# First-layer LayerNorm scheduling: statistics split from sums, all four opening roots on GpSimd, earlier normalisation of batches 2 and 3

A Trainium2 kernel in raw Bass, reviewed for correctness before it was run.

## The reference

~~~python
import numpy as np
import jax
import jax.numpy as jnp
def _softmax(x, axis=-1):
    return jax.nn.softmax(x, axis=axis)
def _gelu(x):
    return jax.nn.gelu(x, approximate=True)
def _silu(x):
    return jax.nn.silu(x)
def _sigmoid(x):
    return jax.nn.sigmoid(x)
def _layernorm(x, axis=-1, eps=1e-05):
    m = jnp.mean(x, axis=axis, keepdims=True)
    v = jnp.var(x, axis=axis, keepdims=True)
    return (x - m) / jnp.sqrt(v + eps)
def _scatter_add(tgt, idx, src, axis=0):
    return tgt.at[idx].add(src)
def _segment_sum(src, seg, n):
    return jax.ops.segment_sum(src, seg, n)
kernel_name = 'mk_adaln_d2_jaxref_r8_f9ac0c'
def setup_inputs(seed: int=0):
    np.random.seed(seed)
    _w = jnp.asarray
    def _L0_attn_setup():
        import jax, jax.numpy as jnp
        import numpy as np
        D_MODEL = 128
        D_K = 128
        LN_EPS = 1e-05
        key = jax.random.key(seed)
        k1, k2, k3 = jax.random.split(key, 3)
        B, N = (4, 1024)
        J = jax.random.normal(k1, (B, N, D_MODEL), dtype=jnp.float32)
        s = 1.0 / np.sqrt(D_MODEL)
        W_Q = jax.random.uniform(k2, (D_K, D_MODEL), jnp.float32, -s, s)
        W_K = jax.random.uniform(k3, (D_K, D_MODEL), jnp.float32, -s, s)
        gamma = jnp.ones((D_MODEL,), jnp.float32)
        beta = jnp.zeros((D_MODEL,), jnp.float32)
        return {'J': J, 'W_Q': W_Q, 'W_K': W_K, 'gamma': gamma, 'beta': beta}
    _L0_attn_in = _L0_attn_setup()
    def _L0_ffn_setup():
        import jax, jax.numpy as jnp
        import numpy as np
        NUM_EXPERTS = 8
        TOP_K = 2
        D = 128
        H = 4 * D
        B, S = (4, 256)
        key = jax.random.key(seed)
        ks = jax.random.split(key, 8)
        s = 0.02
        return {'x': jax.random.normal(ks[0], (B, S, D), dtype=jnp.float32), 'gate_w': jax.random.normal(ks[1], (NUM_EXPERTS, D), dtype=jnp.float32) * s, 'gate_b': jnp.zeros((NUM_EXPERTS,), dtype=jnp.float32), 'w1': jax.random.normal(ks[2], (NUM_EXPERTS, D, H), dtype=jnp.float32) * s, 'b1': jnp.zeros((NUM_EXPERTS, H), dtype=jnp.float32), 'w2': jax.random.normal(ks[3], (NUM_EXPERTS, H, D), dtype=jnp.float32) * s, 'b2': jnp.zeros((NUM_EXPERTS, D), dtype=jnp.float32)}
    _L0_ffn_in = _L0_ffn_setup()
    _L0_c = _w((lambda *s: np.random.randn(*s).astype(np.float32) * 0.05)(4, 128))
    _L0_wmod = _w((lambda *s: np.random.randn(*s).astype(np.float32) * 0.05)(128, 6 * 128) * 128 ** (-0.5))
    def _L1_attn_setup():
        import jax, jax.numpy as jnp
        import numpy as np
        HEADS = 16
        DIM_HEAD = 64
        ANCHORS = 64
        DIM = 128
        INNER = HEADS * DIM_HEAD
        SCALE = DIM_HEAD ** (-0.5)
        key = jax.random.key(seed)
        ks = jax.random.split(key, 5)
        b, n = (8, 512)
        x = jax.random.normal(ks[0], (b, n, DIM), dtype=jnp.float32)
        W_emb = jax.random.normal(ks[1], (2 * INNER, DIM), dtype=jnp.float32) * DIM ** (-0.5)
        W_anchor = jax.random.normal(ks[2], (ANCHORS, DIM_HEAD), dtype=jnp.float32) * DIM_HEAD ** (-0.5)
        W_out = jax.random.normal(ks[3], (DIM, INNER), dtype=jnp.float32) * INNER ** (-0.5)
        b_out = jnp.zeros((DIM,), dtype=jnp.float32)
        return {'x': x, 'W_emb': W_emb, 'W_anchor': W_anchor, 'W_out': W_out, 'b_out': b_out}
    _L1_attn_in = _L1_attn_setup()
    def _L1_ffn_setup():
        import jax, jax.numpy as jnp
        import numpy as np
        D_IN, D_HID = (128, 512)
        def _ternary(key, shape):
            return jax.random.randint(key, shape, -1, 2).astype(jnp.float32)
        def _tlin(x, w, s):
            return jnp.einsum('bsi,oi->bso', x, w) * s
        key = jax.random.key(seed)
        ks = jax.random.split(key, 12)
        inv = lambda fan: 1.0 / np.sqrt(fan).astype(np.float32)
        return {'x': jax.random.normal(ks[0], (4, 256, D_IN), dtype=jnp.float32), 'w1_w': _ternary(ks[1], (D_HID, D_IN)), 'w1_s': jax.random.uniform(ks[2], (D_HID,), dtype=jnp.float32) * inv(D_IN), 'w2_w': _ternary(ks[3], (D_HID, D_IN)), 'w2_s': jax.random.uniform(ks[4], (D_HID,), dtype=jnp.float32) * inv(D_IN), 'h1_w': _ternary(ks[5], (D_HID, D_HID)), 'h1_s': jax.random.uniform(ks[6], (D_HID,), dtype=jnp.float32) * inv(D_HID), 'h2_w': _ternary(ks[7], (D_HID, D_HID)), 'h2_s': jax.random.uniform(ks[8], (D_HID,), dtype=jnp.float32) * inv(D_HID), 'w3_w': _ternary(ks[9], (D_IN, D_HID)), 'w3_s': jax.random.uniform(ks[10], (D_IN,), dtype=jnp.float32) * inv(D_HID)}
    _L1_ffn_in = _L1_ffn_setup()
    _L1_c = _w((lambda *s: np.random.randn(*s).astype(np.float32) * 0.05)(4, 128))
    _L1_wmod = _w((lambda *s: np.random.randn(*s).astype(np.float32) * 0.05)(128, 6 * 128) * 128 ** (-0.5))
    _d = {'L0_attn_J': _L0_attn_in['J'], 'L0_attn_W_Q': _L0_attn_in['W_Q'], 'L0_attn_W_K': _L0_attn_in['W_K'], 'L0_attn_gamma': _L0_attn_in['gamma'], 'L0_attn_beta': _L0_attn_in['beta'], 'L0_ffn_gate_w': _L0_ffn_in['gate_w'], 'L0_ffn_gate_b': _L0_ffn_in['gate_b'], 'L0_ffn_w1': _L0_ffn_in['w1'], 'L0_ffn_b1': _L0_ffn_in['b1'], 'L0_ffn_w2': _L0_ffn_in['w2'], 'L0_ffn_b2': _L0_ffn_in['b2'], 'L0_c': _L0_c, 'L0_wmod': _L0_wmod, 'L1_attn_W_emb': _L1_attn_in['W_emb'], 'L1_attn_W_anchor': _L1_attn_in['W_anchor'], 'L1_attn_W_out': _L1_attn_in['W_out'], 'L1_attn_b_out': _L1_attn_in['b_out'], 'L1_ffn_w1_w': _L1_ffn_in['w1_w'], 'L1_ffn_w1_s': _L1_ffn_in['w1_s'], 'L1_ffn_w2_w': _L1_ffn_in['w2_w'], 'L1_ffn_w2_s': _L1_ffn_in['w2_s'], 'L1_ffn_h1_w': _L1_ffn_in['h1_w'], 'L1_ffn_h1_s': _L1_ffn_in['h1_s'], 'L1_ffn_h2_w': _L1_ffn_in['h2_w'], 'L1_ffn_h2_s': _L1_ffn_in['h2_s'], 'L1_ffn_w3_w': _L1_ffn_in['w3_w'], 'L1_ffn_w3_s': _L1_ffn_in['w3_s'], 'L1_c': _L1_c, 'L1_wmod': _L1_wmod}
    _x0 = _d['L0_attn_J']
    _d['L0_attn_J'] = jax.random.normal(jax.random.fold_in(jax.random.key(seed), 1), (4, 1024, 128), dtype=_x0.dtype)
    del _x0
    return _d
def reference(L0_attn_J, L0_attn_W_Q, L0_attn_W_K, L0_attn_gamma, L0_attn_beta, L0_ffn_gate_w, L0_ffn_gate_b, L0_ffn_w1, L0_ffn_b1, L0_ffn_w2, L0_ffn_b2, L0_c, L0_wmod, L1_attn_W_emb, L1_attn_W_anchor, L1_attn_W_out, L1_attn_b_out, L1_ffn_w1_w, L1_ffn_w1_s, L1_ffn_w2_w, L1_ffn_w2_s, L1_ffn_h1_w, L1_ffn_h1_s, L1_ffn_h2_w, L1_ffn_h2_s, L1_ffn_w3_w, L1_ffn_w3_s, L1_c, L1_wmod):
    def _L0_attn_ref(J, W_Q, W_K, gamma, beta):
        import jax, jax.numpy as jnp
        import numpy as np
        D_MODEL = 128
        D_K = 128
        LN_EPS = 1e-05
        Q = jnp.einsum('bnd,kd->bnk', J, W_Q)
        K = jnp.einsum('bnd,kd->bnk', J, W_K)
        M = jnp.einsum('bnk,bnd->bkd', K, J)
        J_new = jnp.einsum('bnk,bkd->bnd', Q, M) / jnp.sqrt(jnp.float32(D_K)) + J
        mu = jnp.mean(J_new, axis=-1, keepdims=True)
        var = jnp.mean(jnp.square(J_new - mu), axis=-1, keepdims=True)
        return (J_new - mu) * jax.lax.rsqrt(var + LN_EPS) * gamma + beta
    def _L0_ffn_ref(x, gate_w, gate_b, w1, b1, w2, b2):
        import jax, jax.numpy as jnp
        import numpy as np
        NUM_EXPERTS = 8
        TOP_K = 2
        D = 128
        H = 4 * D
        B, S = (4, 256)
        orig_shape = x.shape
        xf = x.reshape(-1, orig_shape[-1])
        gates = xf @ gate_w.T + gate_b
        weights, indices = jax.lax.top_k(gates, TOP_K)
        weights = jax.nn.softmax(weights, axis=-1)
        out = jnp.zeros_like(xf)
        for e in range(NUM_EXPERTS):
            w_e = jnp.sum(weights * (indices == e), axis=-1, keepdims=True)
            h = jax.nn.gelu(xf @ w1[e] + b1[e], approximate=False)
            out = out + w_e * (h @ w2[e] + b2[e])
        return out.reshape(orig_shape)
    def _L1_attn_ref(x, W_emb, W_anchor, W_out, b_out):
        import jax, jax.numpy as jnp
        import numpy as np
        HEADS = 16
        DIM_HEAD = 64
        ANCHORS = 64
        DIM = 128
        INNER = HEADS * DIM_HEAD
        SCALE = DIM_HEAD ** (-0.5)
        b, n, _ = x.shape
        emb = x @ W_emb.T
        qk, v = jnp.split(emb, 2, axis=-1)
        qk = qk.reshape(b, n, HEADS, DIM_HEAD).transpose(0, 2, 1, 3)
        v = v.reshape(b, n, HEADS, DIM_HEAD).transpose(0, 2, 1, 3)
        anchor_B = qk @ W_anchor.T * SCALE
        attn = jax.nn.softmax(anchor_B, axis=-1)
        s = jnp.sum(attn, axis=-2)
        recip = s ** (-1.0)
        recip = jnp.where(jnp.isinf(recip), 0.0, recip)
        out = jnp.einsum('bhna,bhnd->bhad', attn, v)
        out = recip[..., None] * out
        out = jnp.einsum('bhna,bhad->bhnd', attn, out)
        out = out.transpose(0, 2, 1, 3).reshape(b, n, INNER)
        return out @ W_out.T + b_out
    def _L1_ffn_ref(x, w1_w, w1_s, w2_w, w2_s, h1_w, h1_s, h2_w, h2_s, w3_w, w3_s):
        import jax, jax.numpy as jnp
        import numpy as np
        D_IN, D_HID = (128, 512)
        def _ternary(key, shape):
            return jax.random.randint(key, shape, -1, 2).astype(jnp.float32)
        def _tlin(x, w, s):
            return jnp.einsum('bsi,oi->bso', x, w) * s
        h = jax.nn.silu(_tlin(x, w1_w, w1_s)) * _tlin(x, w2_w, w2_s)
        h = jax.nn.gelu(_tlin(h, h1_w, h1_s), approximate=False)
        h = jax.nn.gelu(_tlin(h, h2_w, h2_s), approximate=False)
        return _tlin(h, w3_w, w3_s)
    x = L0_attn_J
    mod = (_silu(L0_c) @ L0_wmod).reshape(L0_c.shape[0], 6, 1, -1)
    sa, ca, ga, sb, cb, gb = (mod[:, 0], mod[:, 1], mod[:, 2], mod[:, 3], mod[:, 4], mod[:, 5])
    ga = (2 * (ga >= 0) - 1) * jnp.maximum(jnp.abs(ga), 0.25)
    gb = (2 * (gb >= 0) - 1) * jnp.maximum(jnp.abs(gb), 0.25)
    h = _layernorm(x, axis=-1) * (1 + ca) + sa
    x = x + ga * _L0_attn_ref(h, L0_attn_W_Q, L0_attn_W_K, L0_attn_gamma, L0_attn_beta)
    h = _layernorm(x, axis=-1) * (1 + cb) + sb
    x = x + gb * _L0_ffn_ref(h, L0_ffn_gate_w, L0_ffn_gate_b, L0_ffn_w1, L0_ffn_b1, L0_ffn_w2, L0_ffn_b2)
    mod = (_silu(L1_c) @ L1_wmod).reshape(L1_c.shape[0], 6, 1, -1)
    sa, ca, ga, sb, cb, gb = (mod[:, 0], mod[:, 1], mod[:, 2], mod[:, 3], mod[:, 4], mod[:, 5])
    ga = (2 * (ga >= 0) - 1) * jnp.maximum(jnp.abs(ga), 0.25)
    gb = (2 * (gb >= 0) - 1) * jnp.maximum(jnp.abs(gb), 0.25)
    h = _layernorm(x, axis=-1) * (1 + ca) + sa
    x = x + ga * _L1_attn_ref(h, L1_attn_W_emb, L1_attn_W_anchor, L1_attn_W_out, L1_attn_b_out)
    h = _layernorm(x, axis=-1) * (1 + cb) + sb
    x = x + gb * _L1_ffn_ref(h, L1_ffn_w1_w, L1_ffn_w1_s, L1_ffn_w2_w, L1_ffn_w2_s, L1_ffn_h1_w, L1_ffn_h1_s, L1_ffn_h2_w, L1_ffn_h2_s, L1_ffn_w3_w, L1_ffn_w3_s)
    return x
_drawn_inputs = setup_inputs
def setup_inputs(seed=0):
    import zlib
    import numpy as np
    out = dict(_drawn_inputs(seed))
    spreads = {'L0_attn_gamma': (1.0, 0.2),
     'L0_attn_beta': (0.0, 0.1),
     'L0_ffn_gate_b': (0.0, 0.1),
     'L0_ffn_b1': (0.0, 0.1),
     'L0_ffn_b2': (0.0, 0.1),
     'L1_attn_b_out': (0.0, 0.1)}
    factors = {}
    for name, (base, spread) in spreads.items():
        noise = np.random.default_rng([zlib.crc32(name.encode()), seed]).standard_normal(out[name].shape)
        drawn = base * np.exp(spread * noise) if base else spread * noise
        out[name] = jnp.asarray(drawn.astype(out[name].dtype))
    for name, factor in factors.items():
        out[name] = (out[name] * factor).astype(out[name].dtype)
    return out
~~~

## The kernel before

This version passed the check below.

Parts that the change does not touch are left out, as marked.

~~~python
import itertools
from contextlib import ExitStack
import concourse.bass as bass
from concourse import mybir
ALU = mybir.AluOpType
ACT = mybir.ActivationFunctionType
F32 = mybir.dt.float32
F32R = mybir.dt.float32r
I32 = mybir.dt.int32
U32 = mybir.dt.uint32
X = mybir.AxisListType.X
B, N, D = 4, 1024, 128
T = N // 128
G, GT = 2, 4
GW = GT * 128
E, HC = 8, 4
H, DH, A = 16, 64, 64
AC = H * A // 128
EPS = 1e-5
ACT_HI = (0, 2)
TOP_K = 2
REGION = B * N + GW
HW = GW // 2
WIDE, HALVES = B * N * TOP_K // GW, E - 1
NT = WIDE + HALVES
TILE_ORDER = [16, 0, 1, 17, 2, 3, 4, 18, 5, 6, 7, 19, 8, 9, 10, 20, 11, 12, 13, 21, 14, 15, 22]
DUMMY = E * REGION
LATE_LOADS = 10
REST_FROM = 4
NCOL = 9
C1A0, SA0, C1B0, SB0, GA1, GABO, C1B1, SB1, GBS3 = range(NCOL)
NROW = 5
R_GG, R_GBETA, R_GB0, R_C1A1, R_SA1 = range(NROW)
TINY = 2.938737e-39
TAKEN = -3.0e38
ROOT_BITS = 1597463007.0
PREP_STEPS, MAIN_STEPS = 12, 84
# ... lines 38 to 82 left out
def build(nc, ins, out):
    ctx = ExitStack()
    with ctx:
        def sb(name, shape, dt=F32):
            return ctx.enter_context(nc.sbuf_tensor(name, shape, dt))
        def sem(name):
            return ctx.enter_context(nc.semaphore(name))
# ... lines 90 to 135 left out
        LNS = ("L0a", "L0i", "L0b", "L1a", "L1b")
# ... lines 137 to 216 left out
        ps = ctx.enter_context(nc.psum_tensor("ps", [128, 8, 512], F32))
        scratch = nc.dram_tensor("rows_by_batch", (B, NROW * 128), F32, kind="Internal").ap()
        wsplit = nc.dram_tensor("w_split", (E, 128, 2048), F32, kind="Internal").ap()
        disp = nc.dram_tensor("rows_by_expert", (DUMMY + GW, 128), F32, kind="Internal").ap()
        ydisp = nc.dram_tensor("y_by_expert", ((2 * WIDE + HALVES) * HW, 128), F32, kind="Internal").ap()
        gs2, ts, cs, bs, tiles_ = range(G), range(T), range(HC), range(B), range(NT)
        bgs = [(b, g) for b in bs for g in gs2]
        l_mod, l_mod1, l_ln, l_small, l_rows, l_rows1, l_scr, l_ffn, l_emb, l_dummy, l_pad = (sem(n) for n in
            ("mod_loaded", "mod1_loaded", "gamma_beta_loaded", "small_loaded", "rows_loaded", "rows1_loaded", "rows_written",
             "ffn_loaded", "emb_loaded", "dummy_written", "pads_written"))
        l_x = [sem(f"x_loaded{b}") for b in bs]
        l_w = [sem(f"w_loaded{q}") for q in range(2)]
        w_stored = [sem(f"w_stored{q}") for q in range(2)]
        scattered = [sem(f"scattered{b}") for b in range(2)]
        u_pool, u_silu = sem("consts_made"), sem("silu_made")
        pe_setup = Once(sem("pe_setup"), ["cols0", "raw0", "raw1", "ww", "rows", "cols", "rest"])
        dve_setup = Once(sem("dve_setup"), ["modt0", "wwt", "consts", "rows1", "rows", "modt", "jv", "rest", "flag"])
        act_raw, pool_rows, pool_mod = Once(sem("act_raw"), range(2)), sem("pool_rows"), sem("pool_mod")
        pool_beta = sem("pool_beta")
# ... lines 236 to 239 left out
        pe_zT, pe_h0 = Once(sem("pe_zT"), bgs), Once(sem("pe_h0"), bgs)
        pe_gram, pe_P = Once(sem("pe_gram"), bs), Once(sem("pe_P"), bs)
        pe_raw, pe_jn = Once(sem("pe_raw"), bgs), Once(sem("pe_jn"), bgs)
        pe_zbT, pe_h1 = Once(sem("pe_zbT"), bgs), Once(sem("pe_h1"), bgs)
        pe_gate, pe_rank, pe_cnt = Once(sem("pe_gate"), bs), Once(sem("pe_rank"), bs), sem("pe_cnt")
        act_z, act_zb = Once(sem("act_z"), bgs[1:]), Once(sem("act_zb"), bgs[1:])
        dve_z = Once(sem("dve_z"), ["z", "zb"])
        act_h0T, act_h0 = Once(sem("act_h0T"), bgs), Once(sem("act_h0"), bgs)
        act_h1T, act_h1 = Once(sem("act_h1T"), bgs), Once(sem("act_h1"), bgs)
        act_gs, act_th = Once(sem("act_gs"), bs), Once(sem("act_th"), bs)
        dve_var = {k: Once(sem(f"dve_var_{k}"), bs) for k in ("L0a", "L0i", "L0b")}
        dve_nmr = {k: Once(sem(f"dve_nmr_{k}"), bs) for k in ("L0a", "L0b")}
        POOL_ROOTS = {"L0a": 3, "L0i": 2, "L0b": 1}
        pool_rs = {k: Once(sem(f"pool_rs_{k}"), range(n)) for k, n in POOL_ROOTS.items()}
        dve_pm, dve_pcat = Once(sem("dve_pm"), bs), Once(sem("dve_pcat"), bs)
        dve_x1 = Once(sem("dve_x1"), bgs)
        dve_gap, dve_sel, dve_w = (Once(sem(n), bs) for n in ("dve_gap", "dve_sel", "dve_w"))
        dve_rank, dve_pos = Once(sem("dve_rank"), bs), Once(sem("dve_pos"), bs)
        dve_tot, dve_meta, dve_ypos = Once(sem("dve_tot"), bs), sem("dve_meta"), sem("dve_ypos")
        jcs = [(j, c) for j in tiles_ for c in cs]
        m_w1 = [sem(f"m_w1_{s}") for s in range(3)]
        m_w2 = [sem(f"m_w2_{s}") for s in range(3)]
        m_x = [sem(f"m_x{s}") for s in range(3)]
        y_stored = [sem(f"y_stored{s}") for s in range(2)]
        mp_x, mp_f, mp_s, mp_y = (Once(sem(n), o) for n, o in
# ... lines 265 to 272 left out
        def loaded(sems, j):
            return sems[j % len(sems)], 16 * (j // len(sems) + 1)
        out_stored = [[sem(f"out_stored{i}{g}") for g in gs2] for i in range(2)]
        gathered = [sem(f"gathered{s}") for s in spans(0)]
        pe_res = Events(sem("pe_res"), [("A", 0), ("h3T", 0), ("A", 1), ("h3T", 1), ("F", 0), ("F", 1)])
        pe_h2T = Spans(sem("pe_h2T"))
        pe_logits = Events(sem("pe_logits"), ts)
        pe_maxT = Events(sem("pe_maxT"), ts)
        pe_shift = Events(sem("pe_shift"), ts)
        pe_z = Events(sem("pe_z"), ts)
        pe_attnT = Events(sem("pe_attnT"), [(t, h) for t in ts for h in range(2)])
        pe_fin = Events(sem("pe_fin"), ["s"] + [("C", j) for j in range(4)] + [("O", g) for g in gs2])
        def ffn_jobs(g, part):
# ... lines 286 to 292 left out
        act_hT = Spans(sem("act_hT"))
        act_maxT = Events(sem("act_maxT"), ts)
        act_exp = Events(sem("act_exp"), ts)
        act_attnT = Events(sem("act_attnT"), [(t, h) for t in ts for h in range(2)])
        act_zs = Events(sem("act_zs"), ["z"])
        act_y = Events(sem("act_y"), [("A", 0), ("A", 1), ("F", 0), ("F", 1)])
# ... lines 299 to 325 left out
        REST_PARTS = [(fab, 0), (fh1, 0), (fh1, 1024), (fh2, 0), (fh2, 1024), (fy, 0)]
        HT_BANKS = (6, 7, 0, 0)
        def hT_place(s, b):
            n = 128 * len(span(s, b))
            return (s, s, slice(0, n)) if b else (HT_BANKS[s], s // G, slice(s % G * n, (s % G + 1) * n))
        def all_gathered(s, b):
            return gathered[s], 16 * TOP_K * (len(span(s, 0)) + GT * b)
        sets = {(0, "ab"): 0, (0, "h1"): 1, (1, "ab"): 0, (0, "h2"): 2, (1, "h1"): 1, (1, "h2"): 0}
        set_free = {(0, "ab"): (pe_fin, ("O", 1)), (0, "h1"): (pe_fin, ("O", 1)),
# ... lines 335 to 337 left out
        FFN_BANKS = 6
        def ffn_bank(*job):
            return 2 + (ffn_outs.index(job) + 1) % FFN_BANKS
        def second_use(sems, i, n):
            return sems[i % 2], n * (i // 2 + 1)
        def z_done(b, g):
            return act_z.done((b, g)) if b or g else dve_z.done("z")
        def zb_done(b, g):
# ... lines 346 to 348 left out
        GATES, RANKS, COUNTS = slice(0, T * E), slice(T * E, 2 * T * E), slice(2 * T * E, 2 * T * E + E)
# ... lines 350 to 354 left out
        def over_tiles(row, b, n):
            return rows[:, b, row, :].unsqueeze(1).broadcast_to([128, n, 128])
        block = ctx.enter_context(nc.Block())
        def by_tile(ap):
            return ap.rearrange("(p t) d -> p t d", t=T)
        @block.sync
        def _(sp):
            def load(dst, src, s):
                sp.dma_start(dst, src).then_inc(s, 16)
            for ev in every:
                if ev.credit():
                    sp.sem_inc(ev.sem, ev.credit())
            load(silu[:, :], ins["cT"], l_mod)
            load(xa[:, 0], by_tile(ins["x"][0]), l_x[0])
            load(wm[:, 0, :], ins["wmod"][:, 0:768], l_mod)
            load(wm[:, 1, :], ins["wmod"][:, 768:1536], l_mod1)
            load(gb_rows[0:B, 0, :], ins["gamma"].partition_broadcast(B), l_ln)
            load(gb_rows[0:B, 1, :], ins["beta"].partition_broadcast(B), l_ln)
            for dst, src in [(wkq[:, 0, :], ins["W_K"]), (wkq[:, 1, :], ins["W_Q"]), (gatew[:, :], ins["gate_w"]),
                             (bout[:, :], ins["b_out"]), (fs[:, :], ins["scales"]), (b1[:, :], ins["b1"]),
                             (b2[:, :], ins["b2"]), (gateb[:, :], ins["gate_b"].partition_broadcast(128))]:
                load(dst, src, l_small)
            for b in range(1, B):
                load(xa[:, b], by_tile(ins["x"][b]), l_x[b])
            def expert_weights(q):
                for i, w in enumerate(("w1", "w2")):
                    load(raw[q % 2][:, i].rearrange("p e n -> p (e n)"), ins[w][:, q * 1024:(q + 1) * 1024], l_w[q % 2])
            expert_weights(0)
            for i, s in enumerate((l_rows, l_rows1)):
                r = (slice(0, R_GB0), slice(R_GB0, NROW))[i]
                there = scratch.rearrange("b (r d) -> b r d", r=NROW)[:, r, :]
                sp.wait_ge(*(dve_setup.done("rows1") if i else (pool_rows, 1)))
                load(there, all_rows[0:B, r], l_scr)
                sp.wait_ge(l_scr, 16 * (i + 1))
                load(rows[:, :, r, :], there.partition_broadcast(128), s)
            expert_weights(1)
            sp.wait_ge(u_pool, 10)
            load(disp[DUMMY:DUMMY + GW, :].rearrange("(p i) d -> p i d", i=GT), zeros[:, :, :], l_dummy)
            for q in range(4):
                sp.wait_ge(*(w_lo if q else pool_lo).done((q, 1)))
                load(wsplit[2 * q:2 * q + 2].rearrange("e p n -> p e n"),
                     f(parts[q % 2][:, :, :, :, :]).rearrange("p e w s n -> p e (w s n)"), w_stored[q % 2])
                if q + 2 < 4:
                    expert_weights(q + 2)
                if q == 2:
                    sp.wait_ge(*second_use(w_stored, 2, 16))
                    load(ffn_raw[:, :], ins["ffn"], l_ffn)
            sp.wait_ge(dve_meta, 1)
            sp.nop(nofuse=True)
            row = sp.alloc_register("row")
            which = sp.alloc_register("which")
            for e in range(E):
                sp.reg_load(row, padrow[0:1, e:e + 1])
                load(disp[bass.ds(sp.snap(row), GW), :].rearrange("(p i) d -> p i d", i=GT), zeros[:, :, :], l_pad)
            def weights(j, i):
                sp.reg_load(which, expert[0:1, TILE_ORDER[j]:TILE_ORDER[j] + 1])
                load(f(wbuf[:, j % 3, i]).rearrange("p s n -> p (s n)"),
                     wsplit[bass.ds(sp.snap(which), 1), :, i * 1024:(i + 1) * 1024].rearrange("o p n -> p (o n)"),
                     (m_w1, m_w2)[i][j % 3])
            def tile_rows(j):
                n = width(j) // 128
                sp.reg_load(row, xbase[0:1, TILE_ORDER[j]:TILE_ORDER[j] + 1])
                load(xs[:, j % 3, 0:n], disp[bass.ds(sp.snap(row), n * 128), :].rearrange("(p i) d -> p i d", i=n),
                     m_x[j % 3])
            def store_y(j):
                sp.wait_ge(*md_y.done(j))
                n, at_ = width(j) // 128, first_row(j)
                load(ydisp[at_:at_ + n * 128, :].rearrange("(p i) d -> p i d", i=n), ysb[:, j % 2, 0:n], y_stored[j % 2])
            for q in (2, 3):
# ... lines 424 to 465 left out
        def _(pool):
# ... lines 467 to 482 left out
            gp.memset(zeros[:, :, :], 0.0).then_inc(u_pool, 1)
            def rstd(k, b):
                pool.wait_ge(*dve_var[k].done(b))
                gp.tensor_tensor(rs[k][:, b, :], ve[k][:, :], neghalf[:, :], ALU.pow)\
                    .then_inc(*pool_rs[k].raise_(b))
# ... lines 488 to 495 left out
            def settled(ins_):
                done[0] += 1
                ins_.then_inc(pool_mod, 1)
                pool.wait_ge(pool_mod, done[0])
            rstd("L0a", 0)
            pool.wait_ge(*act_raw.done(0))
            mj = mod[0:B, 0].rearrange("p (a j) d -> p j a d", a=2)
            w_, r_ = work[0:B], all_rows[0:B]
            settled(gp.tensor_scalar(w_[:, 0:2, :], mj[:, 2], 0.0, 2.0, ALU.is_ge, ALU.mult))
            settled(gp.tensor_scalar(w_[:, 0:2, :], w_[:, 0:2, :], -1.0, None, ALU.add))
            settled(gp.tensor_tensor(w_[:, 2:4, :], w_[:, 0:2, :], mj[:, 2], ALU.mult))
            settled(gp.tensor_scalar(w_[:, 2:4, :], w_[:, 2:4, :], 0.25, None, ALU.max))
            settled(gp.tensor_tensor(mj[:, 2], w_[:, 0:2, :], w_[:, 2:4, :], ALU.mult))
            pool.wait_ge(l_ln, 32)
            settled(gp.tensor_tensor(r_[:, R_GG, :], mod[0:B, 0, 2, :], gb_rows[0:B, 0, :], ALU.mult))
            gp.tensor_tensor(r_[:, R_GBETA, :], mod[0:B, 0, 2, :], gb_rows[0:B, 1, :], ALU.mult).then_inc(pool_rows, 1)
            rstd("L0a", 1)
            rstd("L0i", 0)
            pool.wait_ge(l_rows, 16)
            pool.wait_ge(*act_z.done((1, 1)))
            gp.tensor_tensor(xa[:, 1], xa[:, 1], over_tiles(R_GBETA, 1, T), ALU.add).then_inc(pool_beta, 1)
            rstd("L0b", 0)
            pool.wait_ge(*zb_done(0, 0))
            pool.wait_ge(*w_hi.done(0))
            for i in range(2):
                gp.tensor_tensor(parts[0][:, :, i, 1, :], raw[0][:, i], f(parts[0][:, :, i, 0, :]), ALU.subtract)\
                    .then_inc(*pool_lo.raise_((0, i)))
            rstd("L0a", 2)
            rstd("L0i", 1)
            for b in bs:
                scatter(b, ts)
            def gather(b, places):
                for t, k in places:
                    s = [s for s in spans(b) if t in span(s, b)][0]
                    if b and (t, k) == (s * GT, 0):
                        pool.wait_ge(*dve_comb.now(s if b > 1 else 2 * s + 1, b - 1))
                    gp.indirect_dma_start(yb[:, k, t, :], None, ydisp,
                                          bass.IndirectOffsetOnAxis(ypos[:, b, k, t:t + 1].bitcast(U32), 0))\
                        .then_inc(gathered[s], 16)
            def rstd1(k, g, b):
                t_ = span_at(g, b) if k == "L1a" else slice(g * GT, (g + 1) * GT)
                pool.wait_ge(*var[k].now(g, b))
                gp.tensor_tensor(rs[k][:, 0, t_], ve[k][:, t_], neghalf[:, t_], ALU.pow).then_inc(*root[k].raise_(g))
            def modulate(s, b):
                pool.wait_ge(*norm["L1a"].now(s, b))
                h, n = hn[:, span_at(s, b), :], len(span(s, b))
                gp.tensor_tensor(h, h, over_tiles(R_C1A1, b, n), ALU.mult).then_inc(*pool_mul.raise_(s))
                pool.wait_ge(*pool_mul.now(s, b))
# ... lines 544 to 549 left out
            pool.wait_ge(y_stored[1], 16 * (NT // 2))
            places = [(t, k) for t in ts for k in range(TOP_K)]
            gather(0, places[0:8])
            prepared(0, 0)
# ... lines 554 to 595 left out
        def _(act):
# ... lines 597 to 611 left out
            def normalize(k, src, dst, b, ev):
                act.wait_ge(*dve_nmr[k].done(b))
                for t in ts if b else range(GT, T):
                    last = sc.activation(dst[:, t, :], src[:, t, :], ACT.Identity, scale=rs[k][:, b, t:t + 1],
                                         bias=nmr[k][:, b, t:t + 1])
                    if t % GT == GT - 1:
                        last.then_inc(*ev.raise_((b, t // GT)))
            def z_made(b):
                if b >= 2:
                    act.wait_ge(*pe_zT.done((b - 2, 1)))
# ... lines 622 to 670 left out
                    h0T_out(b, g)
                for g in gs2:
                    h0_out(b, g)
                gram_out(b)
            raw_out(0)
            z_made(0)
            raw_out(1)
            act.wait_ge(*dve_setup.done("modt0"))
            first_half(0)
            expert_hi(0)
            z_made(1)
            first_half(1)
            act.wait_ge(*dve_setup.done("modt"))
            for b in bs:
                zb_made(b)
                for g in gs2:
                    h1T_out(b, g)
                for g in gs2:
                    h1_out(b, g)
                if b + 2 < B:
                    z_made(b + 2)
                tanh(b)
                if b + 2 < B:
                    first_half(b + 2)
                if b < B - 1:
                    expert_hi(b + 1)
            act.wait_ge(l_ffn, 16)
            for i, (w, at_, n) in enumerate(L1_PARTS):
                copy(w[:, 0, :], ffn_raw[:, at_:at_ + n]).then_inc(*f_hi.raise_(i))
            def x_hi(j):
                act.wait_ge(*mp_x.done(j))
                if j >= 2:
                    act.wait_ge(*mp_f.done((j - 2, HC - 1)))
# ... lines 704 to 872 left out
        def _(dve):
            v = nc.vector
            flat = "p a n -> p (a n)"
            first, second = [sem("dve_chain_a"), 0], [sem("dve_chain_b"), 0]
            chains = {"setup": first, "rows": first, "experts": first, **{b: second for b in bs}}
            def settle(own, ins_):
                chain = chains[own]
                chain[1] += 1
                ins_.then_inc(chain[0], 1)
                dve.wait_ge(chain[0], chain[1])
            def settle_alone(own, ins_):
                settle(own, ins_)
                v.memset(pad[:, :], 0.0)
            def tile_stats(own, srcs, to=stats):
                for i, s in enumerate(srcs):
                    last = v.bn_stats(to[:, i, :], s)
                settle_alone(own, last)
            def norm_stats(own, k, at_, srcs, to=stats):
                n = len(srcs)
                if to is stats:
                    tile_stats(own, srcs)
                for i in range(n):
                    last = v.bn_aggr(mv[k][:, at_ + i, :], to[:, i, :])
                settle(own, last)
                return v.tensor_scalar(ve[k][:, at_:at_ + n], mv[k][:, at_:at_ + n, 1], EPS, None, ALU.add)
            def split(own, dst_hi, dst_lo, src, ev, job):
                settle(own, v.tensor_copy(dst_hi, src))
                v.tensor_tensor(dst_lo, src, f(dst_hi), ALU.subtract).then_inc(*ev.raise_(job))
            def over_e(ap):
                return ap.unsqueeze(2).broadcast_to([128, T, E])
            def over_t(ap):
                return ap.unsqueeze(1).broadcast_to([128, T, E])
            def over_j(ap, n=E):
                return ap.unsqueeze(1).broadcast_to([128, NT, n])
            def inverse_root(k, b):
                own, y, v_ = "rows", rs[k][:, b, :], ve[k][:, :]
                dve.wait_ge(*dve_var[k].done(b))
                settle(own, v.tensor_scalar(y.bitcast(I32), v_.bitcast(I32), -0.5, ROOT_BITS, ALU.mult, ALU.add))
                for _ in range(3):
                    settle(own, v.tensor_tensor(newton[:, 0, :], y, v_, ALU.mult))
                    settle(own, v.scalar_tensor_tensor(newton[:, 1, :], newton[:, 0, :], -0.5, y, ALU.mult, ALU.mult))
                    settle(own, v.scalar_tensor_tensor(y, newton[:, 1, :], 1.5, y, ALU.add, ALU.mult))
            def norm_ready(k, b):
                if b >= POOL_ROOTS[k]:
                    inverse_root(k, b)
                minus_mean(k, b)
            def half_normalized(k, dst, job):
                for t in range(GT):
                    last = v.tensor_scalar(dst[:, 0, t, :], xa[:, 0, t, :], mv[k][:, t, 0:1], rs[k][:, 0, t:t + 1],
                                           ALU.subtract, ALU.mult)
                last.then_inc(*dve_z.raise_(job))
            def beta(b):
                dve.wait_ge(*act_z.done((b, 1)))
                if b == 0:
                    dve.wait_ge(*dve_z.done("z"))
                row = over_tiles(R_GBETA, b, T) if b else first_rows[:, 1, :].unsqueeze(1).broadcast_to([128, T, 128])
                settle("rows", v.tensor_tensor(xa[:, b], xa[:, b], row, ALU.add))
            def first_stats(b, to=stats):
                if to is stats:
                    dve.wait_ge(l_x[b], 16)
                norm_stats("rows", "L0a", 0, [xa[:, b, t, :] for t in ts], to).then_inc(*dve_var["L0a"].raise_(b))
            def minus_mean(k, b):
                if b < POOL_ROOTS[k]:
                    dve.wait_ge(*pool_rs[k].done(b))
                v.scalar_tensor_tensor(nmr[k][:, b, :], mv[k][:, :, 0], -1.0, rs[k][:, b, :], ALU.mult, ALU.mult)\
                    .then_inc(*dve_nmr[k].raise_(b))
            def centred(b):
                own = "rows"
                dve.wait_ge(*pe_P.done(b))
                if b >= 2:
                    dve.wait_ge(*pe_jn.done((b - 2, 1)))
                v.scalar_tensor_tensor(pm[:, b % 2, :], ps[:, 1, 128:256], D ** -0.5, ident[:, :], ALU.mult, ALU.add)\
                    .then_inc(*dve_pm.raise_(b))
# ... lines 946 to 950 left out
                v.scalar_tensor_tensor(pcat[:, b % 2, :], pm[:, b % 2, :], pmean[:, :],
                                       rows[:, b, R_GG, :] if b else first_rows[:, 0, :], ALU.add, ALU.mult)\
                    .then_inc(*dve_pcat.raise_(b))
            def jn(t, bank):
                return ps[:, bank + t // GT, (t % GT) * 128:(t % GT + 1) * 128]
            def inner_stats(b):
                for g in gs2:
                    dve.wait_ge(*pe_raw.done((b, g)))
                norm_stats("rows", "L0i", 0, [jn(t, 2) for t in ts]).then_inc(*dve_var["L0i"].raise_(b))
            def residual_1(b, halves=gs2):
                if b == 1 and 0 in halves:
                    dve.wait_ge(pool_beta, 1)
                if b < POOL_ROOTS["L0i"] and 0 in halves:
                    dve.wait_ge(*pool_rs["L0i"].done(b))
                for g in halves:
                    dve.wait_ge(*pe_jn.done((b, g)))
                    for t in range(g * GT, (g + 1) * GT):
                        last = v.scalar_tensor_tensor(xa[:, b, t, :], jn(t, 4), rs["L0i"][:, b, t:t + 1], xa[:, b, t, :],
                                                      ALU.mult, ALU.add)
                    last.then_inc(*dve_x1.raise_((b, g)))
                if 1 in halves:
                    dve.wait_ge(*dve_x1.done((b, 1)))
            def second_stats(b):
                v.memset(pad[:, :], 0.0)
                norm_stats("rows", "L0b", 0, [xa[:, b, t, :] for t in ts]).then_inc(*dve_var["L0b"].raise_(b))
            def choose(b):
                own = "rows"
                dve.wait_ge(*pe_gate.done(b))
                settle(own, v.tensor_tensor(gt[:, :, :], ps[:, 6, GATES].rearrange("p (t e) -> p t e", t=T),
# ... lines 980 to 1012 left out
            SIZE, START, SHIFT, WIDE_AT, HALF_AT, PAST = 0, 1, 2, 3, 4, 5
            wide, half = slice(0, E), slice(E, 2 * E)
            def plan_tiles():
# ... lines 1016 to 1046 left out
                settle(own, v.tensor_reduce(mten[:, 4, :], ended_at[:, :, :], X, ALU.add))
                settle(own, v.scalar_tensor_tensor(mten[:, 5, :], at_, float(GW), mten[:, 4, :], ALU.mult, ALU.add))
                settle(own, v.tensor_tensor(mten[:, 5, :], mten[:, 5, :], mten[:, 2, :], ALU.add))
                settle(own, v.tensor_tensor(mten[:, 3, :], which, mten[:, 3, :], ALU.subtract))
# ... lines 1051 to 1062 left out
            def y_positions():
                own = "rows"
                size, start, shift = mseg[:, SIZE, :], mseg[:, START, :], mseg[:, SHIFT, :]
                past, n = mseg[:, PAST, 0:1], B * TOP_K * T
# ... lines 1067 to 1077 left out
                settle(own, v.tensor_tensor(moved[:, :, :], moved[:, :, :], over_n(step), ALU.mult))
                settle(own, v.tensor_tensor(moved[:, :, :], moved[:, :, :], over_n(shift[:, wide]), ALU.subtract))
                settle(own, v.tensor_tensor(moved[:, :, :], moved[:, :, :],
                                            chosen[:, :, :, :, :].rearrange("p b k t e -> p (b k t) e"), ALU.mult))
                settle(own, v.tensor_reduce(movedf[:, :], moved[:, :, :], X, ALU.add))
                settle(own, v.tensor_tensor(movedf[:, :], movedf[:, :], posn, ALU.add))
                v.tensor_copy(ypos[:, :, :, :].rearrange("p b k t -> p (b k t)"), movedf[:, :]).then_inc(dve_ypos, 1)
            def remainders(q, i):
                dve.wait_ge(*w_hi.done(q))
                v.tensor_tensor(parts[q % 2][:, :, i, 1, :], raw[q % 2][:, i], f(parts[q % 2][:, :, i, 0, :]),
                                ALU.subtract).then_inc(*w_lo.raise_((q, i)))
            first_stats(0)
            dve.wait_ge(*pe_setup.done("cols0"))
            pt = ps[:, 1, 0:2 * B].rearrange("p (j b) -> p b j", b=B)
            v.tensor_scalar(modt[:, :, C1A0], pt[:, :, 0], 1.0, None, ALU.add)
            v.tensor_copy(modt[:, :, SA0], pt[:, :, 1]).then_inc(*dve_setup.raise_("modt0"))
            norm_ready("L0a", 0)
            half_normalized("L0a", z, "z")
            dve.wait_ge(*pe_setup.done("ww"))
            v.tensor_copy(wwt[:, :], ps[:, 6, 0:128]).then_inc(*dve_setup.raise_("wwt"))
            dve.wait_ge(u_pool, 9)
            v.tensor_copy(ltri[:, :], tri_f[:, :])
            v.tensor_copy(ones_r[:, :], ones_f[:, :]).then_inc(*dve_setup.raise_("consts"))
            first_stats(1)
            dve.wait_ge(*act_raw.done(1))
            mj = mod[0:B, 1].rearrange("p (a j) d -> p j a d", a=2)
            w_, r_ = work1[0:B], all_rows[0:B]
            v.tensor_scalar(mj[:, 1], mj[:, 1], 1.0, None, ALU.add)
            v.tensor_scalar(w_[:, 0:2, :], mj[:, 2], 0.0, 2.0, ALU.is_ge, ALU.mult)
            settle("setup", v.scalar_tensor_tensor(w_[:, 2:4, :], mj[:, 2], -1.0, mj[:, 2], ALU.mult, ALU.max))
            settle("setup", v.tensor_scalar(w_[:, 2:4, :], w_[:, 2:4, :], 0.25, None, ALU.max))
            settle("setup", v.scalar_tensor_tensor(mj[:, 2], w_[:, 0:2, :], -1.0, w_[:, 2:4, :], ALU.add, ALU.mult))
            v.tensor_copy(r_[:, R_C1A1, :], mod[0:B, 1, 1, :])
            v.tensor_copy(r_[:, R_SA1, :], mod[0:B, 1, 0, :])
            v.tensor_scalar(mod[0:B, 0, 4, :], mod[0:B, 0, 4, :], 1.0, None, ALU.add)
            dve.wait_ge(pool_rows, 1)
            v.tensor_copy(r_[:, R_GB0, :], mod[0:B, 0, 5, :]).then_inc(*dve_setup.raise_("rows1"))
            dve.wait_ge(*pe_setup.done("rows"))
            v.tensor_copy(first_rows[:, :, :].rearrange("p r d -> p (r d)"), ps[:, 6, 0:256])\
                .then_inc(*dve_setup.raise_("rows"))
            dve.wait_ge(*dve_setup.done("rows"))
            centred(0)
            norm_ready("L0a", 1)
            beta(0)
            inner_stats(0)
            dve.wait_ge(l_x[2], 16)
            tile_stats("rows", [xa[:, 2, t, :] for t in ts], next_stats)
            residual_1(0)
            second_stats(0)
            centred(1)
            dve.wait_ge(l_small, 8 * 16)
            dve.wait_ge(*pe_setup.done("cols"))
            pt = ps[:, 6, 0:6 * B].rearrange("p (j b) -> p b j", b=B)
            v.tensor_copy(modt[:, :, C1B0:GA1 + 1], pt[:, :, 0:3])
            v.tensor_scalar(modt[:, :, GABO], pt[:, :, 2], bout[:, :], None, ALU.mult)
            v.tensor_copy(modt[:, :, C1B1:SB1 + 1], pt[:, :, 3:5])
            v.tensor_scalar(modt[:, :, GBS3], pt[:, :, 5], fs[:, 4 * HC:4 * HC + 1], None, ALU.mult).then_inc(*dve_setup.raise_("modt"))
            settle("setup", v.tensor_copy(jv[:, :], ps[:, 6, 128:160]))
            norm_ready("L0b", 0)
            half_normalized("L0b", zb, "zb")
            v.tensor_scalar(order[:, :], jv[:, 0:E], -1.0, float(E), ALU.mult, ALU.add)
            v.tensor_scalar(erow[:, :], jv[:, 0:E], float(REGION), None, ALU.mult)
            v.tensor_scalar(tot[:, :], jv[:, 0:E], 0.0, None, ALU.mult).then_inc(*dve_setup.raise_("jv"))
            first_stats(2, next_stats)
            inner_stats(1)
            dve.wait_ge(*dve_setup.done("jv"))
            def both(q):
                for i in range(2):
                    remainders(q, i)
            norm_ready("L0a", 2)
            choose(0)
            residual_1(1, (0,))
            positions(0)
            residual_1(1, (1,))
            second_stats(1)
            norm_ready("L0b", 1)
            first_stats(3)
            inverse_root("L0a", 3)
            minus_mean("L0a", 3)
            v.tensor_scalar(thr[:, :], jv[:, 0:E], float(GW), None, ALU.mult)
            settle("setup", v.tensor_scalar(unit[:, :], jv[:, 0:NT], 0.5, WIDE / 2.0, ALU.mult, ALU.add))
            v.tensor_tensor(unit[:, :], unit[:, :], jv[:, 0:NT], ALU.min)
            settle("setup", v.tensor_tensor(upto[:, :, :], jv[:, 0:2 * E].unsqueeze(1).broadcast_to([128, 2 * E, 2 * E]),
                                            jv[:, 0:2 * E].unsqueeze(2).broadcast_to([128, 2 * E, 2 * E]), ALU.is_le))
            for b in range(1, B):
                totals(b - 1)
                weights(b - 1)
                if b + 1 < B:
                    centred(b + 1)
                    beta(b + 1)
                    inner_stats(b + 1)
                    inverse_root("L0i", b + 1)
                for q in ((), (1,), (2, 3))[b - 1]:
                    both(q)
# ... lines 1172 to 1175 left out
                if b + 1 < B:
                    second_stats(b + 1)
                    norm_ready("L0b", b + 1)
            totals(B - 1)
            weights(B - 1)
# ... lines 1181 to 1183 left out
            for i in range(4):
                w, at_, n = L1_PARTS[i]
                dve.wait_ge(*f_hi.done(i))
                v.tensor_tensor(w[:, 1, :], ffn_raw[:, at_:at_ + n], f(w[:, 0, :]), ALU.subtract).then_inc(f_lo, 1)
            def x_lo(j):
                dve.wait_ge(*ma_hi.done(j))
# ... lines 1190 to 1241 left out
            def stats_of(k, g, b):
                v.memset(pad[:, :], 0.0)
                ts_ = norm_tiles(k, g, b)
                norm_stats(b, k, ts_[0], [xb[:, b % 2, t, :] for t in ts_]).then_inc(*var[k].raise_(g))
            def normalized(k, g, b):
                dve.wait_ge(*root[k].now(g, b))
# ... lines 1248 to 1295 left out
            def hidden(g, part, b, midway=None):
# ... lines 1297 to 1306 left out
                for c in cs:
# ... lines 1308 to 1322 left out
                    else:
# ... lines 1324 to 1327 left out
                        if c == 1 and midway:
                            midway()
            dve.wait_ge(u_rest, len(REST_PARTS))
            v.tensor_reduce(rest[:, 0:1], rest[:, :], X, ALU.max).then_inc(*dve_setup.raise_("rest"))
            dve.wait_ge(*pe_setup.done("rest"))
# ... lines 1333 to 1420 left out
        def _(pe):
            te = nc.tensor
            def transposes(bank, srcs, rows_=128):
                for i, s in enumerate(srcs):
                    last_ = te.transpose(ps[0:rows_, bank, i * 128:(i + 1) * 128], s, ident[:, :])
# ... lines 1426 to 1436 left out
            def z_transposed(b, g):
                pe.wait_ge(*z_done(b, g))
                if b:
                    pe.wait_ge(*(act_h0.done((0, g)) if b == 1 else act_h1.done((b - 2, g))))
# ... lines 1441 to 1467 left out
            def jn_raw(b):
                pe.wait_ge(*dve_pm.done(b))
                if b:
                    pe.wait_ge(*dve_var["L0i"].done(b - 1))
                for g in gs2:
                    rows_times(b, 2, pm[:, b % 2, :], g, pe_raw)
# ... lines 1474 to 1532 left out
            te.matmul(ps[:, 6, 0:256], ident[0:B, 0:1].broadcast_to([B, 128]),
                      all_rows[0:B, 0:2, :].rearrange("p r d -> p (r d)"), start=True, stop=True)\
                .then_inc(*pe_setup.raise_("rows"))
            product(0)
            jn_raw(0)
            jn_centred(0)
            for g in gs2:
                z_transposed(1, g)
            pe.wait_ge(*dve_setup.done("rows"))
            for j, (l, at_) in enumerate([(0, 4), (0, 3), (1, 2), (1, 4), (1, 3), (1, 5)]):
                te.transpose(ps[:, 6, j * B:(j + 1) * B], mod[0:B, l, at_, :], ident[0:B, 0:B])
# ... lines 1544 to 1625 left out
            def logits(t, b):
                pe.wait_ge(*dve_hTa.now(t // len(span(0, b)), b))
                pe.wait_ge(*(act_exp.now(t - 2, b) if t >= 2 else act_ffn.before((1, "h2", 2 * t + 1), b)))
                tok = slice((t % GT) * 128, (t % GT + 1) * 128)
# ... lines 1630 to 1819 left out
def kernel(**inputs):
# ... lines 1821 to 1852 left out
    aps = {k: nc.dram_tensor(f"in_{k}", a.shape, mybir.dt.from_np(a.dtype), kind="ExternalInput").ap()
           for k, a in arrays.items()}
    out = nc.dram_tensor("out_x", (B, N, D), F32, kind="ExternalOutput").ap()
# ... lines 1856 to 1859 left out
~~~

## The change

The change takes the first LayerNorm of batches 2 and 3 off the later critical path. The per-tile statistics of a batch are taken as soon as its rows arrive, and a new step, `first_sums`, aggregates them once the previous batch has finished with the shared mean and variance buffers. GpSimd now computes all four `L0a` reciprocal roots, which replaces the last `L0a` Newton chain on the Vector engine. The Scalar engine normalises batch 2 before it waits for `modt`, and batch 3 inside the first trip of its loop; batch 1 is loaded earlier to feed this.

~~~diff
--- before.py
+++ after.py
@@ -248,9 +248,9 @@
         act_h1T, act_h1 = Once(sem("act_h1T"), bgs), Once(sem("act_h1"), bgs)
         act_gs, act_th = Once(sem("act_gs"), bs), Once(sem("act_th"), bs)
         dve_var = {k: Once(sem(f"dve_var_{k}"), bs) for k in ("L0a", "L0i", "L0b")}
         dve_nmr = {k: Once(sem(f"dve_nmr_{k}"), bs) for k in ("L0a", "L0b")}
-        POOL_ROOTS = {"L0a": 3, "L0i": 2, "L0b": 1}
+        POOL_ROOTS = {"L0a": 4, "L0i": 2, "L0b": 1}
         pool_rs = {k: Once(sem(f"pool_rs_{k}"), range(n)) for k, n in POOL_ROOTS.items()}
         dve_pm, dve_pcat = Once(sem("dve_pm"), bs), Once(sem("dve_pcat"), bs)
         dve_x1 = Once(sem("dve_x1"), bgs)
         dve_gap, dve_sel, dve_w = (Once(sem(n), bs) for n in ("dve_gap", "dve_sel", "dve_w"))
@@ -366,16 +366,17 @@
                     sp.sem_inc(ev.sem, ev.credit())
             load(silu[:, :], ins["cT"], l_mod)
             load(xa[:, 0], by_tile(ins["x"][0]), l_x[0])
             load(wm[:, 0, :], ins["wmod"][:, 0:768], l_mod)
+            load(xa[:, 1], by_tile(ins["x"][1]), l_x[1])
             load(wm[:, 1, :], ins["wmod"][:, 768:1536], l_mod1)
             load(gb_rows[0:B, 0, :], ins["gamma"].partition_broadcast(B), l_ln)
             load(gb_rows[0:B, 1, :], ins["beta"].partition_broadcast(B), l_ln)
             for dst, src in [(wkq[:, 0, :], ins["W_K"]), (wkq[:, 1, :], ins["W_Q"]), (gatew[:, :], ins["gate_w"]),
                              (bout[:, :], ins["b_out"]), (fs[:, :], ins["scales"]), (b1[:, :], ins["b1"]),
                              (b2[:, :], ins["b2"]), (gateb[:, :], ins["gate_b"].partition_broadcast(128))]:
                 load(dst, src, l_small)
-            for b in range(1, B):
+            for b in range(2, B):
                 load(xa[:, b], by_tile(ins["x"][b]), l_x[b])
             def expert_weights(q):
                 for i, w in enumerate(("w1", "w2")):
                     load(raw[q % 2][:, i].rearrange("p e n -> p (e n)"), ins[w][:, q * 1024:(q + 1) * 1024], l_w[q % 2])
@@ -510,8 +511,9 @@
             settled(gp.tensor_tensor(r_[:, R_GG, :], mod[0:B, 0, 2, :], gb_rows[0:B, 0, :], ALU.mult))
             gp.tensor_tensor(r_[:, R_GBETA, :], mod[0:B, 0, 2, :], gb_rows[0:B, 1, :], ALU.mult).then_inc(pool_rows, 1)
             rstd("L0a", 1)
             rstd("L0i", 0)
+            rstd("L0a", 2)
             pool.wait_ge(l_rows, 16)
             pool.wait_ge(*act_z.done((1, 1)))
             gp.tensor_tensor(xa[:, 1], xa[:, 1], over_tiles(R_GBETA, 1, T), ALU.add).then_inc(pool_beta, 1)
             rstd("L0b", 0)
@@ -519,10 +521,10 @@
             pool.wait_ge(*w_hi.done(0))
             for i in range(2):
                 gp.tensor_tensor(parts[0][:, :, i, 1, :], raw[0][:, i], f(parts[0][:, :, i, 0, :]), ALU.subtract)\
                     .then_inc(*pool_lo.raise_((0, i)))
-            rstd("L0a", 2)
             rstd("L0i", 1)
+            rstd("L0a", 3)
             for b in bs:
                 scatter(b, ts)
             def gather(b, places):
                 for t, k in places:
@@ -679,17 +681,18 @@
             first_half(0)
             expert_hi(0)
             z_made(1)
             first_half(1)
+            z_made(2)
             act.wait_ge(*dve_setup.done("modt"))
             for b in bs:
                 zb_made(b)
                 for g in gs2:
                     h1T_out(b, g)
                 for g in gs2:
                     h1_out(b, g)
-                if b + 2 < B:
-                    z_made(b + 2)
+                if b == 0:
+                    z_made(3)
                 tanh(b)
                 if b + 2 < B:
                     first_half(b + 2)
                 if b < B - 1:
@@ -886,16 +889,16 @@
             def tile_stats(own, srcs, to=stats):
                 for i, s in enumerate(srcs):
                     last = v.bn_stats(to[:, i, :], s)
                 settle_alone(own, last)
-            def norm_stats(own, k, at_, srcs, to=stats):
-                n = len(srcs)
-                if to is stats:
-                    tile_stats(own, srcs)
+            def aggregated(own, k, at_, n, of=stats):
                 for i in range(n):
-                    last = v.bn_aggr(mv[k][:, at_ + i, :], to[:, i, :])
+                    last = v.bn_aggr(mv[k][:, at_ + i, :], of[:, i, :])
                 settle(own, last)
                 return v.tensor_scalar(ve[k][:, at_:at_ + n], mv[k][:, at_:at_ + n, 1], EPS, None, ALU.add)
+            def norm_stats(own, k, at_, srcs):
+                tile_stats(own, srcs)
+                return aggregated(own, k, at_, len(srcs))
             def split(own, dst_hi, dst_lo, src, ev, job):
                 settle(own, v.tensor_copy(dst_hi, src))
                 v.tensor_tensor(dst_lo, src, f(dst_hi), ALU.subtract).then_inc(*ev.raise_(job))
             def over_e(ap):
@@ -927,11 +930,16 @@
                     dve.wait_ge(*dve_z.done("z"))
                 row = over_tiles(R_GBETA, b, T) if b else first_rows[:, 1, :].unsqueeze(1).broadcast_to([128, T, 128])
                 settle("rows", v.tensor_tensor(xa[:, b], xa[:, b], row, ALU.add))
             def first_stats(b, to=stats):
-                if to is stats:
-                    dve.wait_ge(l_x[b], 16)
-                norm_stats("rows", "L0a", 0, [xa[:, b, t, :] for t in ts], to).then_inc(*dve_var["L0a"].raise_(b))
+                dve.wait_ge(l_x[b], 16)
+                tile_stats("rows", [xa[:, b, t, :] for t in ts], to)
+            def first_sums(b, of=stats):
+                if b:
+                    dve.wait_ge(*dve_nmr["L0a"].done(b - 1))
+                if b == 1:
+                    dve.wait_ge(*z_done(0, 0))
+                aggregated("rows", "L0a", 0, T, of).then_inc(*dve_var["L0a"].raise_(b))
             def minus_mean(k, b):
                 if b < POOL_ROOTS[k]:
                     dve.wait_ge(*pool_rs[k].done(b))
                 v.scalar_tensor_tensor(nmr[k][:, b, :], mv[k][:, :, 0], -1.0, rs[k][:, b, :], ALU.mult, ALU.mult)\
@@ -1086,20 +1094,23 @@
                 dve.wait_ge(*w_hi.done(q))
                 v.tensor_tensor(parts[q % 2][:, :, i, 1, :], raw[q % 2][:, i], f(parts[q % 2][:, :, i, 0, :]),
                                 ALU.subtract).then_inc(*w_lo.raise_((q, i)))
             first_stats(0)
+            first_sums(0)
             dve.wait_ge(*pe_setup.done("cols0"))
             pt = ps[:, 1, 0:2 * B].rearrange("p (j b) -> p b j", b=B)
             v.tensor_scalar(modt[:, :, C1A0], pt[:, :, 0], 1.0, None, ALU.add)
             v.tensor_copy(modt[:, :, SA0], pt[:, :, 1]).then_inc(*dve_setup.raise_("modt0"))
+            first_stats(1)
             norm_ready("L0a", 0)
             half_normalized("L0a", z, "z")
             dve.wait_ge(*pe_setup.done("ww"))
             v.tensor_copy(wwt[:, :], ps[:, 6, 0:128]).then_inc(*dve_setup.raise_("wwt"))
             dve.wait_ge(u_pool, 9)
             v.tensor_copy(ltri[:, :], tri_f[:, :])
             v.tensor_copy(ones_r[:, :], ones_f[:, :]).then_inc(*dve_setup.raise_("consts"))
-            first_stats(1)
+            first_sums(1)
+            first_stats(2, next_stats)
             dve.wait_ge(*act_raw.done(1))
             mj = mod[0:B, 1].rearrange("p (a j) d -> p j a d", a=2)
             w_, r_ = work1[0:B], all_rows[0:B]
             v.tensor_scalar(mj[:, 1], mj[:, 1], 1.0, None, ALU.add)
@@ -1119,11 +1130,11 @@
             centred(0)
             norm_ready("L0a", 1)
             beta(0)
             inner_stats(0)
-            dve.wait_ge(l_x[2], 16)
-            tile_stats("rows", [xa[:, 2, t, :] for t in ts], next_stats)
+            first_sums(2, next_stats)
             residual_1(0)
+            minus_mean("L0a", 2)
             second_stats(0)
             centred(1)
             dve.wait_ge(l_small, 8 * 16)
             dve.wait_ge(*pe_setup.done("cols"))
@@ -1137,24 +1148,22 @@
             half_normalized("L0b", zb, "zb")
             v.tensor_scalar(order[:, :], jv[:, 0:E], -1.0, float(E), ALU.mult, ALU.add)
             v.tensor_scalar(erow[:, :], jv[:, 0:E], float(REGION), None, ALU.mult)
             v.tensor_scalar(tot[:, :], jv[:, 0:E], 0.0, None, ALU.mult).then_inc(*dve_setup.raise_("jv"))
-            first_stats(2, next_stats)
             inner_stats(1)
+            first_stats(3)
+            first_sums(3)
             dve.wait_ge(*dve_setup.done("jv"))
             def both(q):
                 for i in range(2):
                     remainders(q, i)
-            norm_ready("L0a", 2)
             choose(0)
+            minus_mean("L0a", 3)
             residual_1(1, (0,))
             positions(0)
             residual_1(1, (1,))
             second_stats(1)
             norm_ready("L0b", 1)
-            first_stats(3)
-            inverse_root("L0a", 3)
-            minus_mean("L0a", 3)
             v.tensor_scalar(thr[:, :], jv[:, 0:E], float(GW), None, ALU.mult)
             settle("setup", v.tensor_scalar(unit[:, :], jv[:, 0:NT], 0.5, WIDE / 2.0, ALU.mult, ALU.add))
             v.tensor_tensor(unit[:, :], unit[:, :], jv[:, 0:NT], ALU.min)
             settle("setup", v.tensor_tensor(upto[:, :, :], jv[:, 0:2 * E].unsqueeze(1).broadcast_to([128, 2 * E, 2 * E]),
~~~

## The check

The check is the build for the chip, then a run in the instruction-level simulator with its race detector on. The run must end, and the outputs must be finite and agree with the reference within bounds. The ways it can end:

A. it passes
B. a data race: two accesses to the same memory (SBUF, PSUM or DRAM) that nothing orders, a PSUM bank conflict among them
C. a semaphore race: a wait that different increments can meet, or an increment or clear that is not ordered with a wait and can change what the wait sees
D. deadlock or hang: instructions wait on each other for ever, whether the build finds the cycle, the simulator stops, or the run times out
E. NaN or inf turns up in an output or on the way
F. wrong values: finite, but they differ from the reference by more than the check allows
G. a read of memory that was never written or still holds another tile's data, or an access out of bounds
H. the build refuses the kernel: no space, an operand or instruction that the hardware rules do not allow, or a check of the builder such as low-precision accumulation
I. the chip stops the program with an error

## The review, before the run

**Shared `mv["L0a"]` and `ve["L0a"]`** have no batch index, so this is the first risk.
- `first_sums(b)` overwrites both. It first waits on `dve_nmr["L0a"].done(b - 1)`, raised by `minus_mean(b-1)`.
- `minus_mean(b-1)` itself waits on `pool_rs`, since `b < POOL_ROOTS[k]` holds for all four batches. GpSimd's read of `ve` and Vector's read of `mv` are therefore both finished.
- For b=1, `half_normalized` also reads `mv`; `dve.wait_ge(*z_done(0, 0))` covers it.
- In Vector program order `minus_mean` 0, 1, 2 precede `first_sums` 1, 2, 3, so no self-wait can block.

**`stats` and `next_stats`.**
- `stats` is used in the order first 0, first 1, inner 0, inner 1, first 3, second 1. Each `aggregated` settles its last `bn_aggr` before the next `bn_stats`.
- Nothing between `first_stats(1)` and `first_sums(1)` touches `stats`.
- `next_stats` holds batch 2 across `inner_stats(0)`, which uses `stats`. Among the visible lines it has no other user.

**Counts.**
- `pool_rs["L0a"]` now has four jobs, and GpSimd raises 0, 1, 2, 3 in that order. `dve_var` and `dve_nmr` are also raised 0 to 3.
- `act_z` is still raised in `bgs[1:]` order.
- Every `l_x[b]` gets one load of 16. Moving `xa[:, 1]` forward changes no shared count.

**`rs` across engines.** GpSimd writes `rs["L0a"][:, 2]` and `[:, 3]`. Scalar waits on `dve_nmr`, raised after Vector waited on `pool_rs`, so the order is transitive. The DMA write of `xa[:, b]` reaches Scalar by the same chain. `beta(2)` and `beta(3)` still wait on `act_z.done((b, 1))`.

**`z` slots.** `z_made(2)` and `z_made(3)` wait on `pe_zT.done((0, 1))` and `((1, 1))`, so the old halves have been transposed before they are overwritten.

**PSUM.** Formerly `z_done(2, g)` implied that `h1_out(0)` was finished; now it does not. `z_transposed` keeps an explicit wait, `act_h1.done((b - 2, g))`, so the transpose bank is guarded per half. Four 128-column fp32 transposes fill one 2 KiB bank, which fits a bank per half.

**Deadlock, `z_made(2)`.**
- Scalar waits for `minus_mean("L0a", 2)`, which sits after `residual_1(0)`.
- That needs `pe_jn` of batch 0 and roots `L0i` 0 and `L0a` 2.
- GpSimd reaches them before `l_rows` and before any later Scalar work. `first_sums(2)` comes right after `inner_stats(0)`. Nothing here needs `zb_made(0)`.

**Deadlock, `z_made(3)`.**
- It needs `minus_mean("L0a", 3)`, placed after `choose(0)`.
- `choose(0)` waits on `pe_gate.done(0)`, which needs the h1 work of batch 0. Scalar issues `h1T_out` and `h1_out` for it before `z_made(3)`.
- Root 3 on GpSimd follows `rstd("L0i", 1)`. The waits ahead of it are `pool_beta`'s inputs, `L0b` 0, `zb_done(0, 0)` and `w_hi.done(0)`. All are met by Vector before `choose(0)` or by Scalar before its loop.
- `first_sums(3)` precedes `choose(0)`, and `scatter` comes after root 3, so GpSimd is not stuck behind positions.
- The cycle would close only if `choose` waited for `tanh(0)`. Its body is partly omitted. The separate `weights(b)` step and the `dve_gap`/`act_th` pair place that wait in `weights`, which runs later.

**Numerics.** Batch 3 moves from three Newton steps to the same `pow` with -0.5 that the other batches use. The mean and variance formulas are unchanged.

**API.** `norm_stats` lost its `to` argument. Visible callers (`inner_stats`, `second_stats`, `stats_of`) pass four arguments.

**Least trust:** `z_made(3)` in trip 0, ahead of `tanh(0)`, because it ties Scalar to Vector work behind the gate. Next is any omitted PE wait that leaned on the old, later `z_done`.

Chances: A 86, B 5, C 1, D 5, E 0.5, F 1, G 0.5, H 0.5, I 0.5.

Forecast: A.

## The result

The version passed the check. It also gave the right result on a Trainium2 chip.

## An earlier try

An earlier version of this change failed with a data race:

~~~text
RaceCondition: Single-core race (core 0)
WRITE(mv_L0a) without proper synchronization with prior op READ(mv_L0a) which is DVE instruction #30, but this WRITE is only synchronized with DVE instructions through #28.
Prior Instruction I-3268 : DVE TensorScalarPtr wait:S[pool_rs_L0a]>=1 out=[dt.float32@nmr_L0a_set:[[32, 128], [1, 8]]] in=[dt.float32@mv_L0a_set:[[16, 128], [2, 8]], -1, dt.float32@rs_L0a_set:[[32, 128], [1, 8]]] op0=AluOpType.mult reverse0=False op1=AluOpType.mult reverse1=False apply_transpose=False is_tensor_scalar_addr=False is_scalar_tensor_tensor=True is_tensor_tensor_scan=False negate_second_output=False  update:S[dve_nmr_L0a]++1
Current Instruction I-3278 : DVE BNStatsAggregate out=[dt.float32@mv_L0a_set:[[16, 128], [1, 2]]] in=[dt.float32@stats_set:[[48, 128], [1, 6]]] 
  Fil
~~~

From that version to this one:

~~~diff
--- before.py
+++ after.py
@@ -928,18 +928,22 @@
                 dve.wait_ge(*act_z.done((b, 1)))
                 if b == 0:
                     dve.wait_ge(*dve_z.done("z"))
                 row = over_tiles(R_GBETA, b, T) if b else first_rows[:, 1, :].unsqueeze(1).broadcast_to([128, T, 128])
                 settle("rows", v.tensor_tensor(xa[:, b], xa[:, b], row, ALU.add))
             def first_stats(b, to=stats):
                 dve.wait_ge(l_x[b], 16)
                 tile_stats("rows", [xa[:, b, t, :] for t in ts], to)
             def first_sums(b, of=stats):
+                if b:
+                    dve.wait_ge(*dve_nmr["L0a"].done(b - 1))
+                if b == 1:
+                    dve.wait_ge(*z_done(0, 0))
                 aggregated("rows", "L0a", 0, T, of).then_inc(*dve_var["L0a"].raise_(b))
             def minus_mean(k, b):
                 if b < POOL_ROOTS[k]:
                     dve.wait_ge(*pool_rs[k].done(b))
                 v.scalar_tensor_tensor(nmr[k][:, b, :], mv[k][:, :, 0], -1.0, rs[k][:, b, :], ALU.mult, ALU.mult)\
                     .then_inc(*dve_nmr[k].raise_(b))
             def centred(b):
                 own = "rows"
                 dve.wait_ge(*pe_P.done(b))
~~~

## Which parts matter

Each of these was run through the same check:

- the change without its part at lines 252 to 370 (from `POOL_ROOTS = {"L0a": 3, "L0i": 2, "L0b": 1}`) of the kernel before: was refused by the build ("IndexError: list index out of range /   line 465, in build: @block.gpsimd /   line 525, in _: rstd("L0a", 3)")
- the change without its part at lines 1094 to 1126 (from `norm_ready("L0a", 0)`) of the kernel before: was refused by the build ("AssertionError: (3, 1) /   line 875, in build: @block.vector /   line 1152, in _: first_sums(3)")

## Why

**The single `mv["L0a"]` buffer.** This is the riskiest place, and the earlier try decides it. `mv` and `ve` carry no batch index, so `first_sums(b)` overwrites what `minus_mean(b - 1)` has just read.

In the kernel before, `first_stats(1)` stood after `norm_ready` and `half_normalized`. Its `tile_stats` settled on a `bn_stats` issued after both, so the following `bn_aggr` was ordered behind their reads. No line named that order; the placement gave it.

The change moves the `bn_stats` of batch 1 ahead of `norm_ready("L0a", 0)` and so takes the settle away. Counting the visible Vector instructions from one:
- 1 to 8 are the `bn_stats` of batch 0, 9 is the memset, 10 to 17 are the `bn_aggr`.
- 18 writes `ve`, and 19 and 20 write `modt`.
- 21 to 28 are the `bn_stats` of batch 1, and 29 is the memset.
- 30 is `minus_mean`, and 31 to 34 are `half_normalized`.

The tool message agrees: the read is "DVE instruction #30" and the write is synchronized "only … through #28". Instruction 28 is the one the last settle waited for.

The repair adds two waits:
- `dve.wait_ge(*dve_nmr["L0a"].done(b - 1))` reaches instruction 30.
- `dve.wait_ge(*z_done(0, 0))`, which is `dve_z.done("z")`, reaches instruction 34. `half_normalized` also reads `mv`, as its per-tile scalar, after `minus_mean`.

The first wait alone would seem to leave 31 to 34 open (not run). For batches 2 and 3, settles from `inner_stats(0)` and `first_stats(3)` already stand after the last reader, so the `dve_nmr` wait appears redundant there (not run).

**`ve["L0a"]` across engines.** GpSimd reads `ve` in `rstd`. Vector waits on `pool_rs` in `minus_mean(b)` before it reaches `first_sums(b + 1)`. For batch 3 no `first_sums` follows; there the wait orders the root itself, and it exists because `POOL_ROOTS` now gives 4.

**The place of root 2 on GpSimd.** In code order, Vector runs `minus_mean("L0a", 2)`, then `second_stats(0)`, which raises `dve_var["L0b"]` for batch 0. GpSimd runs `rstd("L0a", 2)`, then `rstd("L0b", 0)`, which waits for that event. With root 2 left in its old place after `rstd("L0b", 0)`, GpSimd would wait for `second_stats(0)`. Vector would be held before it at `minus_mean`, waiting for root 2. That is a cycle (not run).

**`z_made(3)` in trip 0.** Scalar waits for `minus_mean("L0a", 3)`, which follows `choose(0)` and its wait on `pe_gate.done(0)`. Scalar has already issued `h1T_out` and `h1_out` of batch 0. The pass shows that no cycle closes.

**Order of events.** Both runs with a part left out were stopped while the kernel was being built. Without the `POOL_ROOTS` part, `rstd("L0a", 3)` has no job: "list index out of range". Without the part from line 1094, `first_sums(3)` is refused with `(3, 1)`, which reads as job 3 raised while job 1 was due.

**Not settled.** Both refusals stopped at the build, so they say nothing about timing or ordering at run time. Whether each of the two waits is needed by itself was not run. The gain in time is not shown.

## On a chip

This version also gave the right result on a Trainium2 chip, which does not show that the failed version would go wrong there. The Trainium skill's page "VectorE: DVE Perf Modes" reports stale reads between consecutive Vector instructions with no semaphore; that is read-after-write, and nothing shown measures the write-after-read that the detector refused.

## The review in hindsight

The forecast was right. The deciding step was the first: the review saw that `mv` and `ve` "have no batch index" and looked for every reader. It named both `minus_mean` and `half_normalized`, and matched each with its own wait. The earlier try failed on exactly the first of these pairs.

The deadlock tracing also reached the right end. It placed `z_made(3)` after `h1_out` and before `tanh(0)`, and root 3 ahead of `scatter`. Its claim that all waits ahead of root 3 are met by Vector or Scalar passes over `l_rows`, which a DMA raises after `pool_rows`.

A second slip did no harm either. The list of uses of `stats`, "first 0, first 1, inner 0, inner 1, first 3, second 1", leaves out `second_stats(0)`, which fills `stats` between the two inner passes. The argument survives because every `aggregated` settles its last `bn_aggr` before the next fill.

The review did not say why the new waits had become necessary: the old settle had given the order by its position.

## What to carry to other kernels

When a step is split and its first half is moved earlier, list what the waits in that half were ordering by position, and find a named wait for each in the second half. Here the settle on the `bn_stats` had also protected `mv` from the next `bn_aggr`; moving it produced a race between two instructions of one engine. For a buffer without a batch index, name every reader, since the event raised by one reader does not cover a reader issued after it. When work moves between in-order engines, place each new wait and its holder in code order on every engine in the chain before trusting it.
